# A change to a kernel

A Trainium2 kernel in Tile for eight cores. Each change is traced through the code before it is run; then its result is given, and at the end why.

## The inputs

From the reference program:

~~~python
kernel_name = 'mk_xattn_ffn_d1_seqx_r8_9e0a65'
~~~

The reference program's inputs, by name, type and shape, before any split over the cores:

~~~text
x: bfloat16 [32, 56, 256]
ctx_1024: bfloat16 [32, 1500, 128]
L0_xattn_Wq: bfloat16 [256, 256]
L0_xattn_bq: bfloat16 [256]
L0_xattn_Wk: bfloat16 [128, 256]
L0_xattn_bk: bfloat16 [256]
L0_xattn_Wv: bfloat16 [128, 256]
L0_xattn_bv: bfloat16 [256]
L0_xattn_Wkv_dca: bfloat16 [128, 512]
L0_xattn_bkv_dca: bfloat16 [512]
L0_xattn_qn_w: bfloat16 [16]
L0_xattn_qn_b: bfloat16 [16]
L0_xattn_kn_w: bfloat16 [16]
L0_xattn_kn_b: bfloat16 [16]
L0_xattn_kn_dca_w: bfloat16 [16]
L0_xattn_kn_dca_b: bfloat16 [16]
L0_xattn_Wo: bfloat16 [256, 256]
L0_xattn_bo: bfloat16 [256]
L0_ffn_Wr: bfloat16 [256, 32]
L0_ffn_Wg: bfloat16 [32, 256, 176]
L0_ffn_Wu: bfloat16 [32, 256, 176]
L0_ffn_Wd: bfloat16 [32, 176, 256]
L0_ffn_Wsg: bfloat16 [256, 704]
L0_ffn_Wsu: bfloat16 [256, 704]
L0_ffn_Wsd: bfloat16 [704, 256]
L0_ffn_Wse: bfloat16 [256, 1]
~~~

## The kernel

This version passes the check below. Parts that the changes do not touch are left out, as marked.

~~~python
import numpy as np
import contextlib
import ml_dtypes
import concourse.bass as bass
from concourse import mybir
BF = mybir.dt.bfloat16
F32 = mybir.dt.float32
AF = mybir.ActivationFunctionType
ALU = mybir.AluOpType
AX = mybir.AxisListType
ALL8 = ("core_a", "core_b", "hbm")
G8 = [list(range(8))]
# ... lines 13 to 18 left out
def bc(ap, axis, n):
    sh = list(ap.shape)
    sh[axis] = n
    return ap.broadcast_to(sh)
# ... lines 23 to 37 left out
    for hf in range(2):
# ... lines 39 to 48 left out
    for hf in range(2):
        rep[8 * hf + p // 16, hf, p] = 1
    put("rep", rep.reshape(32, 256))
    first = off
# ... lines 53 to 55 left out
    cross = ok[:, None] * ((a[:, None] == 0) & (a[None, :] == 1))
# ... lines 57 to 64 left out
def kernel(tc, ins, outs):
    nc = tc.nc
    V, S, T, P = nc.vector, nc.scalar, nc.tensor, nc.gpsimd
    ET = mybir.EngineType
    W = {k.replace("L0_xattn_", "").replace("L0_ffn_", ""): v for k, v in ins.items()}
# ... lines 70 to 75 left out
    with contextlib.ExitStack() as es:
        cp = es.enter_context(tc.tile_pool(name="cp", bufs=1))
        wp = es.enter_context(tc.tile_pool(name="wp", bufs=2))
        ps_s = es.enter_context(tc.tile_pool(name="ps_s", bufs=2, space=bass.MemoryType.PSUM))
        ps_z = es.enter_context(tc.tile_pool(name="ps_z", bufs=1, space=bass.MemoryType.PSUM))
# ... lines 81 to 83 left out
        def wps(shape, dt=F32):
            return ps_w.tile(shape, dt, tag="w", name="w")
        def bps_(shape, dt=F32):
            return ps_b.tile(shape, dt, tag="b", name="b")
        def sps(shape, dt=F32):
            return ps_s.tile(shape, dt, tag="s", name="s")
        def mm(out_, lhsT, rhs, start, stop):
            T.matmul(out_, lhsT, rhs, start=start, stop=stop, skip_group_check=True)
        ctx = ins["ctx_1024"]
        xj = ins["x"][:, :, :].rearrange("(i a r) t c -> r a t i c", r=8, a=2)
        xt = cp.tile([128, 2, 256], BF, name="xt")
        C = cp.tile([128, NB], BF, name="C")
        Wq_t = cp.tile([128, 2, 256], BF, name="Wq_t")
        Wcat = cp.tile([128, 4, 256], BF, name="Wcat")
        Wo_t = cp.tile([128, 2, 256], BF, name="Wo_t")
        braw = cp.tile([128, 8], BF, name="braw")
        nvec = cp.tile([128, 4], BF, name="nvec")
        rows = cp.tile([1, 3, 256], BF, name="rows")
        yT = cp.tile([128, 4, 1536], BF, name="yT")
        yd = cp.tile([128, 128], BF, name="yd")
        wl = cp.tile([128, 8], BF, name="wl")
# ... lines 105 to 111 left out
        def cc(name, rows_=128):
            o, n = cols[name]
            return C[0:rows_, o : o + n]
# ... lines 115 to 118 left out
        eps6 = cp.tile([128, 1], F32, name="eps6")
# ... lines 120 to 122 left out
        mhalf = cp.tile([128, 1], F32, name="mhalf")
        V.memset(mhalf[:], -0.5)
        onesr = cp.tile([1, 128], BF, name="onesr")
# ... lines 126 to 135 left out
        P.dma_start(out=Wcat[:, 0, :], in_=W["Wk"][:, :])
        P.dma_start(out=Wcat[:, 1, :], in_=W["Wv"][:, :])
# ... lines 138 to 145 left out
        for hf, nm in ((0, "bk"), (1, "bv")):
            b2 = W[nm][:].rearrange("(h two d) -> two h d", two=2, d=16)
            P.dma_start(out=braw[:, hf : hf + 1], in_=b2[0].unsqueeze(2))
        P.dma_start(out=C[:, 0:nfirst], in_=cst_d[:, 0:nfirst])
        P.dma_start(out=Wq_t[:], in_=W["Wq"][:, :].rearrange("(k p) n -> p k n", p=128))
        P.dma_start(out=rows[:, 0, :], in_=W["bq"][:].unsqueeze(0))
# ... lines 152 to 166 left out
        def late_loads_2():
# ... lines 168 to 170 left out
            for hf, nm in ((0, "bk"), (1, "bv")):
                b2 = W[nm][:].rearrange("(h two d) -> two h d", two=2, d=16)
# ... lines 173 to 199 left out
        csc = cp.tile([128, 3], F32, name="csc")
        ident = cc("ident")
        identf = cp.tile([128, 128], F32, name="identf")
# ... lines 203 to 207 left out
        xln = cp.tile([128, 2, 256], BF, name="xln")
        xlT = cp.tile([128, 2, 2, 128], BF, name="xlT")
        def input_ln(i, norm=True):
            V.bn_stats(st[:, i], xt[:, i, :])
            V.bn_aggr(mv[:, i], st[:, i])
            P.tensor_scalar(rs[:, i : i + 1], mv[:, i, 1:2], 1e-5, None, op0=ALU.add)
            P.tensor_tensor(rs[:, i : i + 1], rs[:, i : i + 1], mhalf[:], ALU.pow)
            if norm:
                V.tensor_scalar(xln[:, i, :], xt[:, i, :], mv[:, i, 0:1], rs[:, i : i + 1], op0=ALU.subtract, op1=ALU.mult)
# ... lines 217 to 226 stand in the diff
        flag_i = cp.tile([1, 1], mybir.dt.int32, name="flag_i")
        def coefs():
            V.scalar_tensor_tensor(nsq[:], qab[:], 16.0 / BOUND_SQ, qab[:], op0=ALU.mult, op1=ALU.mult)
            for _ in range(2):
                V.tensor_tensor(nsq[:, 0], nsq[:, 0], nsq[:, 0], ALU.mult)
        def coefs_max():
            nps = bps_([128, 4])
            mm(nps[:], eighth[:], nsq[:].rearrange("p a b -> p (a b)"), True, True)
            V.reduce_max(nmax[:], nps[:], axis=AX.X)
            V.tensor_scalar(ffc[:], nmax[:], 1.0, None, op0=ALU.is_lt)
# ... lines 237 to 241 left out
        def xl_transpose(J, alloc):
            tp = alloc([128, 2, 128], BF)
            for k in range(2):
                T.transpose(tp[:, k, :], xln[:, J, 128 * k : 128 * k + 128], ident)
            V.tensor_copy(xlT[:, J], tp[:])
        def head_ln_1(dst, src, mm_, n, fast):
            V.reduce_sum(mm_[:, 0], src, axis=AX.X)
            V.scalar_tensor_tensor(dst, bc(mm_[:, 0].unsqueeze(2), 2, 16), -1.0 / 16, src, op0=ALU.mult, op1=ALU.add)
            sq = wp.tile([128, n, 16], F32, tag="hsq", name="hsq", bufs=1)
            if fast:
                S.activation(sq[:], dst, AF.Square)
            else:
                P.tensor_tensor(sq[:], dst, dst, ALU.mult)
            return sq
        def head_ln_2(dst, mm_, sq, fast):
            vv = mm_[:, 1]
            V.reduce_sum(vv, sq[:], axis=AX.X)
            if not fast:
                yield
            S.activation(vv, vv, AF.Ln, bias=eps6[:], scale=1.0 / 16)
            S.activation(vv, vv, AF.Exp, scale=-0.5)
            if not fast:
                yield
            V.tensor_tensor(dst, dst, bc(vv.unsqueeze(2), 2, 16), ALU.mult)
        def build_q(m, j0, nj, h4, eng):
            J = j0 // 2
            src = tqs[:, J, :, j0 % 2 : j0 % 2 + nj, 0:56]
            if eng is S:
                S.activation(QB[m][:, :, j0 : j0 + nj, h4, :], src, AF.Identity, bias=qmask[:, 2 + m, h4 : h4 + 1], scale=qmask[:, m, h4 : h4 + 1])
                return
            eng.tensor_scalar(QB[m][:, :, j0 : j0 + nj, h4, :], src, qmask[:, m, h4 : h4 + 1], qmask[:, 2 + m, h4 : h4 + 1], op0=ALU.mult, op1=ALU.add)
        def q_path(J, alloc, fast=False):
            qps = alloc([128, 16, 16])
            q2 = qps[:].rearrange("p a b -> p (a b)")
            for k in range(2):
                mm(q2, xlT[:, J, k, :], Wq_t[:, k, :], k == 0, False)
            mm(q2, onesr[0:1, :], rows[:, 0, :], False, True)
            sq = head_ln_1(qn[:, J], qps[:], hmq[:, J], 16, fast)
            yield
            yield from head_ln_2(qn[:, J], hmq[:, J], sq, fast)
            yield
            tq = alloc([128, 2, 128])
            for k in range(2):
                T.transpose(tq[:, k, :], qn[:, J, 8 * k : 8 * k + 8, :].rearrange("p a b -> p (a b)"), identf[:])
            dst = tqs[:, J].rearrange("p k a t -> p k (a t)")
            if fast:
                S.activation(dst, tq[:], AF.Copy)
            else:
                V.tensor_copy(dst, tq[:])
            yield
        kst = {}
        def k_alloc(j):
            kst[j] = dict(
# ... lines 295 to 305 stand in the diff
            for q in range(nt):
                mm(kp[m * q : m * q + m], w2[:, m * q : m * q + m], yT[:, j, 512 * c : 512 * c + 512], True, True)
        def k_post(j, c, hf, evac, sqeng, kp):
            d = kst[j]
            cs = slice(512 * c, 512 * c + 512)
            kc, sq = d["kc"], d["sq"]
            if evac == "v":
                V.tensor_scalar(kc[:, hf, cs], kp, bT[:, hf : hf + 1], None, op0=ALU.add)
            else:
                S.activation(kc[:, hf, cs], kp, AF.Identity, bias=bT[:, hf : hf + 1])
            if sqeng == "p":
                P.tensor_tensor(sq[:, hf, cs], kc[:, hf, cs], kc[:, hf, cs], ALU.mult)
            elif sqeng == "v":
                V.tensor_tensor(sq[:, hf, cs], kc[:, hf, cs], kc[:, hf, cs], ALU.mult)
            else:
                S.activation(sq[:, hf, cs], kp, AF.Square, bias=bT[:, hf : hf + 1])
        def k_var(j, chunks, alloc=wps):
            d = kst[j]
            o_ = cols["blkv"][0]
            vp = alloc([128, 512])
            d["vp"] = vp
            for hf in range(2):
                for n_, c in enumerate(chunks):
                    mm(vp[32 * n_ : 32 * n_ + 32, :], C[:, o_ + 32 * hf : o_ + 32 * hf + 32], d["sq"][:, hf, 512 * c : 512 * c + 512], hf == 0, hf == 1)
        def k_rstd(j, chunks):
            d = kst[j]
            lnv = wp.tile([96, 512], F32, tag="lnv", name="lnv", bufs=1)
            rstd = wp.tile([96, 512], BF, tag="rstd", name="rstd")
            d["rstd"] = rstd
            r = 32 * len(chunks)
            S.activation(lnv[0:r], d["vp"][0:r], AF.Ln, bias=eps6[0:r, :])
            S.activation(rstd[0:r], lnv[0:r], AF.Exp, scale=-0.5)
        def k_rep(j, chunks):
            d = kst[j]
            d["rep"] = wp.tile([128, 2, 1536], BF, tag="rep", name="rep", bufs=1)
            for n_, c in enumerate(chunks):
                for hf in range(2):
                    src = d["rstd"][32 * n_ + 8 * hf : 32 * n_ + 8 * hf + 8, :]
                    nc.sync.dma_start(out=d["rep"][:, hf, 512 * c : 512 * c + 512], in_=bc(src.unsqueeze(1), 1, 16))
        def kn_alloc(j):
            kst[j]["kn"] = wp.tile([128, 2, 1536], BF, tag="kn", name="kn")
        def k_mul(j, c, hf, eng):
# ... lines 348 to 350 left out
            cs = slice(512 * c, 512 * c + 512)
            eng.tensor_tensor(d["kn"][:, hf, cs], d["kc"][:, hf, cs], d["rep"][:, hf, cs], ALU.mult)
        def v_unit(j, u, eng="v", nt=4):
            vb = Vb[j % 2]
            t = 2 * u
            vp = wps([128, 2, 256])
            for i in range(2):
                m = 128 // nt
# ... lines 359 to 372 stand in the diff
            P.tensor_copy(Vb[i][:, 11, :, 16:32], bc(bc(csc[:, 1:2].unsqueeze(2), 1, 16), 2, 16))
        stile, ptile, ztile, zfull = {}, {}, {}, {}
        def keep_clock(n):
            for _ in range(n):
                mm(zfull[0][:, 224:512], warm[:, 0:128], warm[:, 0:288], False, False)
        def qk(j, t, shift=None):
            s = sps([128, 2, 512])
            stile[j, t] = s
            if shift:
                for rg in range(2):
# ... lines 383 to 388 left out
        def ex(j, t, guard=True):
            p = wp.tile([128, 2, 448], BF, tag="p", name="p", bufs=4)
            ptile[j, t] = p
            S.activation(p[:], stile[j, t][:, :, 0:448], AF.Exp, scale=ffc[:, 0:1] if guard and j == 0 else 1.0)
        def pv(j, t):
            vb, p = Vb[j % 2], ptile[j, t]
            if t == 0:
                zfull[0] = ps_z.tile([128, 512], F32, tag="z", name="z")
                ztile[j] = zfull[0][:, 0:224].rearrange("p (i q) -> p i q", i=4)
            z = ztile[j]
            for i in range(4):
                rg, hf = i // 2, i % 2
# ... lines 401 to 430 stand in the diff
            for j in range(4):
# ... lines 432 to 443 stand in the diff
        def startup():
            k_alloc(0)
            kp = [wps([128, 512]) for _ in range(2)]
            wk_prep(0)
            wk_prep(1)
            V.bn_stats(st[:, 0], xt[:, 0, :])
            V.bn_aggr(mv[:, 0], st[:, 0])
            P.tensor_copy(identf[:], ident)
            S.activation(rs[:, 0:1], mv[:, 0, 1:2], AF.Ln, bias=eps5[:])
# ... lines 453 to 467 left out
            k_var(0, (0,), lambda sh: ps_z.tile(sh, F32, tag="z", name="z"))
# ... lines 469 to 496 left out
            for h4 in range(4):
                build_q(0, 1, 1, h4, P)
            P.memset(zs[:, :, :, 56:64], 1.0)
            P.memset(zs[:, :, :, 120:128], 1.0)
        startup()
        xBf = cp.tile([128, 2, 256], F32, name="xBf")
        wlo = cp.tile([128, 8, 128], BF, name="wlo")
        wlf = cp.tile([128, 8], F32, name="wlf")
# ... lines 505 to 525 stand in the diff
                dst.rearrange("p (hf rg g d) -> p rg hf g d", hf=2, rg=2, g=4),
                zt[:, :, :, 0:16].rearrange("p (rg hf) g d -> p rg hf g d", rg=2),
# ... lines 528 to 571 stand in the diff
        hTall = cp.tile([128, 2, 2, 128], BF, name="hTall")
        hlT = cp.tile([128, 2, 128], BF, name="hlT")
        sgate = cp.tile([128, 2], F32, name="sgate")
        wfull = cp.tile([128, 32], BF, name="wfull")
        ev = cp.tile([128, 8, 288], BF, name="ev")
        CT = cp.tile([128, 8, 128], BF, name="CT")
        base = cp.tile([128, 32], BF, name="base")
        xeT = cp.tile([128, 2, 128], BF, name="xeT")
        pw = cp.tile([32, 2, 128], BF, name="pw")
        flag2 = cp.tile([1, 1], mybir.dt.int32, name="flag2")
        flag3 = cp.tile([1, 1], mybir.dt.int32, name="flag3")
        act = cp.tile([88, 2, 8, 128], BF, name="act")
        am = cp.tile([88, 2, 128], BF, name="am")
        ye = cp.tile([128, 256], BF, name="ye")
        yall = cp.tile([128, 8, 256], BF, name="yall")
        fin = cp.tile([128, 2, 256], BF, name="fin")
        fall = cp.tile([128, 2, 8, 256], BF, name="fall")
# ... lines 589 to 647 stand in the diff
            V.max(m8[:], lg[:, 0:32])
            V.tensor_scalar(hb[:, J, 256:288], lg[:, 0:32], m8[:, 3:4], csc[:, 2:3], op0=ALU.is_ge, op1=ALU.mult)
            with tc.collective(replica_groups=G8, shared_outs=[ev[:]], sems=1) as cl:
# ... lines 651 to 670 stand in the diff
            V.tensor_copy(mo[:, 0:8, :], ev[:, :, bass.ds(pid_v * 4 + 256, 4)])
            if J:
# ... lines 673 to 679 stand in the diff
                mm(pp[:, 0 : r + 1, :], cc("cross"), bc(mo[:, r : r + 1, :], 1, r + 1), False, r == 7 and J == 0)
                if r < 7:
# ... lines 682 to 691 stand in the diff
                mm(pt[:, 0, :], mk[:, r, :], wlo[:, r, :], False, r == 7 and J == 0)
# ... lines 693 to 717 stand in the diff
            S.activation(th[:, 0:n], gp, AF.Tanh, scale=0.5)
            V.scalar_tensor_tensor(th[:, 0:n], th[:, 0:n], 1.0, gp, op0=ALU.add, op1=ALU.mult)
            V.tensor_tensor(dst, th[:, 0:n], up, ALU.mult)
        def cmat(alloc):
            exm = cc("expand", 32)
            for q in range(2):
# ... lines 724 to 737 stand in the diff
                for i, w_ in enumerate((Wg, Wu)):
# ... lines 739 to 756 stand in the diff
                T.matmul(cpz[:], CT[:, k, :], yall[:, k, :], start=(k == 0), stop=(k == 7))
            V.tensor_tensor(x1[:, J, :], cpz[:], x1[:, J, :], ALU.add)
            yield
        def shared_mm(J, f0, nf, gu):
            for i, w_ in enumerate((Wsg, Wsu)):
                for f in range(nf):
                    for k in range(2):
                        mm(gu[0:88, i, 128 * f : 128 * f + 128], w_[:, k, 88 * (f0 + f) : 88 * (f0 + f) + 88], hTall[:, J, k, :], k == 0 and f == 0 and (i == 0 or nf == 4), k == 1)
# ... lines 765 to 772 left out
        def put_out(J):
            with tc.collective(replica_groups=G8, shared_outs=[fall[:, J]], sems=1) as cl:
                (rsem,) = cl.sems
                cl.remote_dma_broadcast_einops(fall[:, J], fin[:, J, :], remote_sem=rsem, repeat="R p f -> S p R f")
                cl.wait_inc(rsem, 16, acquire=[fall[:, J]])
            for a in range(2):
                nc.sync.dma_start(out=oj[a, J], in_=fall[64 * a : 64 * a + 56, J])
        def shared_steps(J, alloc):
# ... lines 781 to 788 stand in the diff
            ones_b = cp.tile([128, 128], BF, name="ones_b")
            P.memset(ones_b[:], 1.0)
            for J in range(2):
                input_ln(J)
                xl_transpose(J, bps_)
                for _ in q_path(J, bps_):
                    pass
                for m in range(2):
                    for h4 in range(4):
# ... lines 798 to 800 left out
            def scr():
                return wp.tile([128, 448], F32, tag="p", name="mx", bufs=4)
# ... lines 803 to 814 left out
            for rg in range(2):
                sd = dca_qk(rg, bps_)
# ... lines 817 to 819 left out
                sh = wps([128, 448])
                for j in range(4):
                    mm(sh[32 * j : 32 * j + 32, :], ones_b[0:112, 0:32], diag_neg(j % 2, j), True, True)
                V.tensor_tensor(mx[:], mx[:], sh[:], ALU.add)
                S.activation(pd[:, rg, :], mx[:], AF.Exp)
            for J in range(2):
                for _ in dca_out(J):
                    pass
            for j in range(4):
# ... lines 829 to 835 stand in the diff
                for c in range(3):
# ... lines 837 to 843 stand in the diff
                    for rg in range(2):
                        if t == 0:
                            V.tensor_copy(mx2[rg][:], stile[j, t][:, rg, 0:448])
                        else:
                            V.tensor_tensor(mx2[rg][:], mx2[rg][:], stile[j, t][:, rg, 0:448], ALU.max)
                dms = []
                for rg in range(2):
                    col_max(mx2[rg], 1)
                    dms.append(diag_neg(rg, 0))
# ... lines 853 to 856 left out
                take_z(j)
                if j % 2:
                    yield j // 2
        def run(*gs):
            for g in gs:
                for _ in g:
                    pass
        sched = {}
# ... lines 865 to 948 stand in the diff
            shared_mm(1, 4 * q, 4, gu)
            gus.append(gu)
        for q in range(2):
            shared_glu(1, 4 * q, 4, gus[q])
        shared_down(1, wps)
        put_out(1)
        every = [ET.PE, ET.Activation, ET.DVE, ET.Pool, ET.SP]
        rare = nc.values_load(flag3[0:1, 0:1], engines=every, min_val=0, max_val=1)
        with tc.If(rare > 0):
# ... lines 958 to 976 stand in the diff
~~~

## The check

Each version is built for the chip and then run in the instruction-level simulator with its race detector on. The run must end, and the outputs must be finite and agree with the reference within bounds. A version can fail by a data race, a semaphore race, a deadlock, NaN or inf, wrong values, a read of memory that it has not written, or a refusal by the build. The simulator fills memory that was never written with NaN and refuses most reads of bytes that still belong to an earlier tile. Tile gives a tile its slot at its first write; tiles of one tag take their slots in the order in which the code first writes them, while other ready work may be reordered; a deadlock over slots is found when the kernel is built.

## Change 1, to the kernel above

~~~diff
--- before.py
+++ after.py
@@ -217,10 +217,11 @@
         def bias_cols(bps):
             mm(bps[:], cc("cent"), braw[:, 0:2], True, True)
             V.tensor_copy(bT[:], bps[:])
-        qn = cp.tile([128, 2, 16, 16], F32, name="qn")
+        qn = cp.tile([128, 3, 16, 16], F32, name="qn")
         QB = [cp.tile([128, 2, 4, 4, 56], BF if m == 0 else F32, name="QB%d" % m) for m in range(2)]
         hmq = cp.tile([128, 2, 2, 16], F32, name="hmq")
-        tqs = cp.tile([128, 2, 2, 2, 64], F32, name="tqs")
+        tk = cp.tile([128, 6, 128], F32, name="tk")
+        tqs = tk[:, 0:4, :].rearrange("p (j k) (a t) -> p j k a t", j=2, a=2)
         nsq = cp.tile([128, 2, 2], F32, name="nsq")
         nmax = cp.tile([128, 1], F32, name="nmax")
         ffc = cp.tile([128, 1], F32, name="ffc")
@@ -295,11 +296,10 @@
                 kc=wp.tile([128, 2, 1536], BF, tag="kc", name="kc"),
                 sq=wp.tile([128, 2, 1536], BF, tag="sq", name="sq", bufs=1),
             )
-        def k_unit(j, c, hf, evac, sqeng, kp=None, nt=4):
-            if kp is None:
-                kp = wps([128, 512])[:]
+        def k_unit(j, c, hf, evac, sqeng, nt=4):
+            kp = wps([128, 512])[:]
             k_mm(j, c, hf, kp, nt)
-            k_post(j, c, hf, evac, sqeng, kp)
+            return lambda: k_post(j, c, hf, evac, sqeng, kp)
         def k_mm(j, c, hf, kp, nt=1):
             w2 = WKm[:, 8 * hf : 8 * hf + 8, :].rearrange("p a b -> p (a b)")
             m = 128 // nt
@@ -359,14 +359,16 @@
                 for q in range(nt):
                     mm(vp[m * q : m * q + m, i, :], yT[:, j, 128 * (t + i) + m * q : 128 * (t + i) + m * q + m], WVm[:].rearrange("p a b -> p (a b)"), True, True)
             vv = vp[:].rearrange("p u (h d) -> p u h d", d=16)
-            if t < 10:
-                if eng == "v":
-                    V.tensor_copy(vb[:, t : t + 2, :, 0:16], vv)
+            def evac():
+                if t < 10:
+                    if eng == "v":
+                        V.tensor_copy(vb[:, t : t + 2, :, 0:16], vv)
+                    else:
+                        S.activation(vb[:, t : t + 2, :, 0:16], vv, AF.Copy)
                 else:
-                    S.activation(vb[:, t : t + 2, :, 0:16], vv, AF.Copy)
-            else:
-                V.tensor_copy(vb[:, t, :, 0:16], vv[:, 0])
-                V.tensor_scalar(vb[:, t + 1, :, 0:16], vv[:, 1], csc[:, 1:2], None, op0=ALU.mult)
+                    V.tensor_copy(vb[:, t, :, 0:16], vv[:, 0])
+                    V.tensor_scalar(vb[:, t + 1, :, 0:16], vv[:, 1], csc[:, 1:2], None, op0=ALU.mult)
+            return evac
         def vinit(i, lo, hi):
             P.memset(Vb[i][:, lo:hi, :, 16:32], 1.0)
         def vinit_last(i):
@@ -401,30 +403,10 @@
                 for g in range(4):
                     mm(z[32 * g : 32 * g + 32, i, :], vb[:, t, hf * 8 + rg * 4 + g, :], p[:, rg, 224 * hf + 56 * g : 224 * hf + 56 * g + 56], t == 0 and i == 0, t == 11)
         vd = cp.tile([128, 16, 32], F32, name="vd")
-        kd = cp.tile([128, 16, 16], F32, name="kd")
-        hmd = cp.tile([128, 2, 16], F32, name="hmd")
-        ydT = cp.tile([128, 128], BF, name="ydT")
-        kdT = cp.tile([128, 2, 128], F32, name="kdT")
+        hm2 = cp.tile([128, 2, 32], F32, name="hm2")
+        xyT = cp.tile([128, 3, 128], BF, name="xyT")
+        kdT = tk[:, 4:6, :]
         pd = cp.tile([128, 2, 448], F32, name="pd")
-        def dca_prep():
-            yp_ = bps_([128, 128], BF)
-            T.transpose(yp_[:], yd[:], ident)
-            V.tensor_copy(ydT[:], yp_[:])
-            P.memset(vd[:, :, 16:32], 1.0)
-            yield
-            kv = bps_([128, 2, 256])
-            mm(kv[:], ydT[:], Wcat[:, 2:4, :], True, False)
-            mm(kv[:, 0, :], onesr[0:1, 0:128], rows[:, 2, :], False, True)
-            V.tensor_copy(vd[:, :, 0:16], kv[:, 1, :].rearrange("p (h d) -> p h d", d=16))
-            sq_ = head_ln_1(kd[:], kv[:, 0, :].rearrange("p (h d) -> p h d", d=16), hmd, 16, False)
-            yield
-            yield from head_ln_2(kd[:], hmd, sq_, False)
-            yield
-            kt = bps_([128, 2, 128])
-            for k in range(2):
-                T.transpose(kt[:, k, :], kd[:, 8 * k : 8 * k + 8, :].rearrange("p a b -> p (a b)"), identf[:])
-            V.tensor_copy(kdT[:], kt[:])
-            yield
         def dca_qk(rg, alloc):
             sd = alloc([128, 448])
             r = slice(64 * rg, 64 * rg + 64)
@@ -432,12 +414,12 @@
                 for hf in range(2):
                     mm(sd[32 * j : 32 * j + 32, 224 * hf : 224 * hf + 224], kdT[r, hf, 32 * j : 32 * j + 32], QB[1][r, hf, j].rearrange("p a b -> p (a b)"), True, True)
             return sd
-        def dca_pv(z, j):
+        def dca_pv(zd, j):
             r = slice(32 * j, 32 * j + 16)
             for i in range(4):
                 rg, hf = i // 2, i % 2
                 for g in range(4):
-                    mm(z[32 * g : 32 * g + 32, i, :], vd[r, hf * 8 + rg * 4 + g, :], pd[r, rg, 224 * hf + 56 * g : 224 * hf + 56 * g + 56], True, True)
+                    mm(zd[32 * g : 32 * g + 32, j % 2, i, :], vd[r, hf * 8 + rg * 4 + g, :], pd[r, rg, 224 * hf + 56 * g : 224 * hf + 56 * g + 56], True, True)
         zs = cp.tile([128, 2, 4, 128], F32, name="zs")
         cxd = cp.tile([128, 2, 256], F32, name="cxd")
         x1 = cp.tile([128, 2, 256], F32, name="x1")
@@ -505,21 +487,78 @@
         def chain(*gs):
             for g in gs:
                 yield from g
-        def q1_steps():
+        def early_steps():
             V.tensor_scalar(xln[:, 1, :], xt[:, 1, :], mv[:, 1, 0:1], rs[:, 1:2], op0=ALU.subtract, op1=ALU.mult)
-            yield
-            xl_transpose(1, bps_)
-            yield
-            yield from q_path(1, bps_)
-            for m, j0 in ((0, 2), (1, 0), (1, 2)):
+            yield 2
+            tp = bps_([128, 3, 128], BF)
+            for k in range(2):
+                T.transpose(tp[:, k, :], xln[:, 1, 128 * k : 128 * k + 128], ident)
+            T.transpose(tp[:, 2, :], yd[:], ident)
+            yield 1
+            V.tensor_copy(xyT[:], tp[:])
+            P.memset(vd[:, :, 16:32], 1.0)
+            yield 3
+            qk_ = bps_([128, 2, 256])
+            for k in range(2):
+                mm(qk_[:, 0, :], xyT[:, k, :], Wq_t[:, k, :], k == 0, False)
+            mm(qk_[:, 0, :], onesr[0:1, :], rows[:, 0, :], False, True)
+            mm(qk_[:, 1, :], xyT[:, 2, :], Wcat[:, 2, :], True, False)
+            mm(qk_[:, 1, :], onesr[0:1, 0:128], rows[:, 2, :], False, True)
+            yield 1
+            n2 = qn[:, 1:3].rearrange("p j h d -> p (j h) d")
+            sq = head_ln_1(n2, qk_[:].rearrange("p j (h d) -> p (j h) d", d=16), hm2, 32, False)
+            yield 3
+            vps = bps_([128, 256])
+            mm(vps[:], xyT[:, 2, :], Wcat[:, 3, :], True, True)
+            vv = hm2[:, 1]
+            V.reduce_sum(vv, sq[:], axis=AX.X)
+            yield 1
+            V.tensor_copy(vd[:, :, 0:16], vps[:].rearrange("p (h d) -> p h d", d=16))
+            S.activation(vv, vv, AF.Ln, bias=eps6[:], scale=1.0 / 16)
+            S.activation(vv, vv, AF.Exp, scale=-0.5)
+            bvf = cp.tile([128, 2], F32, name="bvf")
+            V.tensor_tensor(bvf[:], braw[:, 4:6], braw[:, 6:8], ALU.add)
+            bvs = cp.tile([128, 2, 2], BF, name="bvs")
+            V.tensor_copy(bvs[:, 0, :], bvf[:])
+            V.tensor_tensor(bvs[:, 1, :], bvf[:], bvs[:, 0, :], ALU.subtract)
+            yield 3
+            V.tensor_tensor(n2, n2, bc(vv.unsqueeze(2), 2, 16), ALU.mult)
+            bops = bps_([128, 256])
+            for i in range(2):
+                for k in range(2):
+                    T.matmul(bops[:], bc(bvs[:, i, k : k + 1], 1, 128), Wo_t[:, k, :], start=(k == 0 and i == 0), stop=False)
+            T.matmul(bops[:], onesr[0:1, :], rows[:, 1, :], start=False, stop=True)
+            yield 1
+            V.tensor_tensor(xBf[:], bc(bops[:].unsqueeze(1), 1, 2), xt[:], ALU.add)
+            yield 3
+            tq = bps_([128, 4, 128])
+            for k in range(4):
+                T.transpose(tq[:, k, :], n2[:, 8 * k : 8 * k + 8, :].rearrange("p a b -> p (a b)"), identf[:])
+            yield 1
+            V.tensor_copy(tk[:, 2:6, :], tq[:])
+            yield 2
+            V.tensor_copy(wlf[:], wl[:])
+            for n_, (m, j0) in enumerate(((1, 0), (1, 2))):
                 for h4 in range(4):
                     build_q(m, j0, 2, h4, P)
+                    V.scalar_tensor_tensor(wlo[:, 4 * n_ + h4, :], cc("same"), wlf[:, 4 * n_ + h4 : 4 * n_ + h4 + 1], cc("cross"), op0=ALU.mult, op1=ALU.add)
                     if h4 % 2:
-                        yield
-        def normalise(zsrc, dst, alloc):
+                        yield 2
+            for h4 in range(4):
+                build_q(0, 2, 2, h4, P)
+            yield 1
+            for rg in range(2):
+                sd = dca_qk(rg, bps_)
+                yield 1
+                S.activation(pd[:, rg, :], sd[:], AF.Exp)
+                yield 3
+            yield from dca_out(0)
+        def norm_t(zsrc, alloc):
             zt = alloc([128, 4, 4, 32])
             for i in range(4):
                 T.transpose(zt[:, i].rearrange("p a b -> p (a b)"), zsrc[:, i, :], identf[:])
+            return zt
+        def norm_div(zt, dst):
             rd = wp.tile([128, 4, 4], F32, tag="rd", name="rd")
             V.reciprocal(rd[:], zt[:, :, :, 16])
             V.tensor_tensor(
@@ -528,44 +567,17 @@
                 bc(rd[:].rearrange("p (rg hf) g -> p rg hf g", rg=2).unsqueeze(4), 4, 16),
                 ALU.mult,
             )
-        def dca_rest():
-            sd0 = dca_qk(0, bps_)
-            yield
-            S.activation(pd[:, 0, :], sd0[:], AF.Exp)
-            sd1 = dca_qk(1, wps)
-            yield
-            S.activation(pd[:, 1, :], sd1[:], AF.Exp)
-            yield
-            for J in range(2):
-                yield from dca_out(J)
         def dca_out(J):
+            zd = bps_([128, 2, 4, 56])
             for a in range(2):
-                zd = bps_([128, 4, 56])
                 dca_pv(zd, 2 * J + a)
-                V.tensor_copy(zs[:, 1, :, 64 * a : 64 * a + 56], zd[:])
-                yield
-            normalise(zs[:, 1], cxd[:, J, :], bps_)
-            yield
-        def bias_steps():
-            bvf = cp.tile([128, 2], F32, name="bvf")
-            V.tensor_tensor(bvf[:], braw[:, 4:6], braw[:, 6:8], ALU.add)
-            bvs = cp.tile([128, 2, 2], BF, name="bvs")
-            V.tensor_copy(bvs[:, 0, :], bvf[:])
-            V.tensor_tensor(bvs[:, 1, :], bvf[:], bvs[:, 0, :], ALU.subtract)
-            yield
-            bops = bps_([128, 256])
-            for i in range(2):
-                for k in range(2):
-                    T.matmul(bops[:], bc(bvs[:, i, k : k + 1], 1, 128), Wo_t[:, k, :], start=(k == 0 and i == 0), stop=False)
-            T.matmul(bops[:], onesr[0:1, :], rows[:, 1, :], start=False, stop=True)
-            V.tensor_tensor(xBf[:], bc(bops[:].unsqueeze(1), 1, 2), xt[:], ALU.add)
-            yield
-        def wlo_steps():
-            V.tensor_copy(wlf[:], wl[:])
-            for r in range(8):
-                V.scalar_tensor_tensor(wlo[:, r, :], cc("same"), wlf[:, r : r + 1], cc("cross"), op0=ALU.mult, op1=ALU.add)
-                if r % 2:
-                    yield
+            yield 1
+            V.tensor_copy(zs[:, 1].rearrange("p i (a t) -> p i a t", a=2)[:, :, :, 0:56], zd[:].rearrange("p a i t -> p i a t"))
+            yield 3
+            zt = norm_t(zs[:, 1], bps_)
+            yield 1
+            norm_div(zt, cxd[:, J, :])
+            yield 3
         hb = cp.tile([128, 2, 288], BF, name="hb")
         hf32 = cp.tile([128, 256], F32, name="hf32")
         hl = cp.tile([128, 256], BF, name="hl")
@@ -589,59 +601,69 @@
         def take_z(j):
             a = j % 2
             V.tensor_copy(zs[:, 0, :, 64 * a : 64 * a + 56], ztile[j])
-        def post(J, alloc):
+        ln2 = cp.tile([128, 2, 3], F32, name="ln2")
+        def lo_part(J):
+            V.tensor_scalar(hf32[:], x1[:, J, :], ln2[:, J, 0:1], ln2[:, J, 2:3], op0=ALU.subtract, op1=ALU.mult)
+            V.tensor_tensor(hl[:], hf32[:], hb[:, J, 0:256], ALU.subtract)
+        def post(J, alloc, lo):
             cf = wp.tile([128, 256], F32, tag="cf", name="cf", bufs=1)
-            normalise(zs[:, 0], cf[:], alloc)
+            zt = norm_t(zs[:, 0], alloc)
+            yield 1
+            norm_div(zt, cf[:])
+            cs_ = wp.tile([128, 2, 256], BF, tag="cs", name="cs", bufs=1)
             V.tensor_tensor(cf[:], cf[:], cxd[:, J, :], ALU.add)
-            cs_ = wp.tile([128, 2, 256], BF, tag="cs", name="cs", bufs=1)
             V.tensor_copy(cs_[:, 0], cf[:])
             V.tensor_tensor(cs_[:, 1], cf[:], cs_[:, 0], ALU.subtract)
-            yield
-            yield
+            yield 3
             ct = alloc([128, 4, 128], BF)
             for k in range(4):
                 T.transpose(ct[:, k, :], cs_[:, k // 2, 128 * (k % 2) : 128 * (k % 2) + 128], ident)
+            yield 1
             cT = wp.tile([128, 4, 128], BF, tag="cT", name="cT", bufs=1)
             V.tensor_copy(cT[:], ct[:])
-            yield
+            yield 3
             ap_ = alloc([128, 256])
             for k in range(4):
                 T.matmul(ap_[:], cT[:, k, :], Wo_t[:, k % 2, :], start=(k == 0), stop=(k == 3))
+            yield 1
             V.tensor_tensor(x1[:, J, :], ap_[:], xBf[:, J, :], ALU.add)
             st2 = wp.tile([128, 6], F32, tag="st2", name="st2")
-            mv2 = wp.tile([128, 2], F32, tag="mv2", name="mv2")
             V.bn_stats(st2[:], x1[:, J, :])
-            V.bn_aggr(mv2[:], st2[:])
-            yield
-            r2 = wp.tile([128, 1], F32, tag="r2", name="r2")
-            P.tensor_scalar(r2[:], mv2[:, 1:2], 1e-5, None, op0=ALU.add)
-            P.tensor_tensor(r2[:], r2[:], mhalf[:], ALU.pow)
-            V.tensor_scalar(hb[:, J, 0:256], x1[:, J, :], mv2[:, 0:1], r2[:, 0:1], op0=ALU.subtract, op1=ALU.mult)
-            V.tensor_scalar(hf32[:], x1[:, J, :], mv2[:, 0:1], r2[:, 0:1], op0=ALU.subtract, op1=ALU.mult)
-            yield
-            ht = alloc([128, 2, 128], BF)
+            V.bn_aggr(ln2[:, J, 0:2], st2[:])
+            P.tensor_scalar(ln2[:, J, 2:3], ln2[:, J, 1:2], 1e-5, None, op0=ALU.add)
+            P.tensor_tensor(ln2[:, J, 2:3], ln2[:, J, 2:3], mhalf[:], ALU.pow)
+            yield 2
+            V.tensor_scalar(hb[:, J, 0:256], x1[:, J, :], ln2[:, J, 0:1], ln2[:, J, 2:3], op0=ALU.subtract, op1=ALU.mult)
+            if lo:
+                lo_part(J)
+            yield 3
+            ht = alloc([128, 4, 128], BF)
             for k in range(2):
                 T.transpose(ht[:, k, :], hb[:, J, 128 * k : 128 * k + 128], ident)
-            V.tensor_copy(hTall[:, J], ht[:])
-            V.tensor_tensor(hl[:], hf32[:], hb[:, J, 0:256], ALU.subtract)
-            yield
-        def gate(lcol, J, scale):
+            if lo:
+                for k in range(2):
+                    T.transpose(ht[:, 2 + k, :], hl[:, 128 * k : 128 * k + 128], ident)
+            yield 1
+            V.tensor_copy(hTall[:, J], ht[:, 0:2])
+            if lo:
+                V.tensor_copy(hlT[:], ht[:, 2:4])
+            yield 3
+        def gate(lcol, J):
             e1 = wp.tile([128, 1], F32, tag="e1", name="e1")
             V.tensor_scalar(e1[:], lcol, -80.0, None, op0=ALU.max)
+            yield 2
             S.activation(e1[:], e1[:], AF.Exp, scale=-1.0)
-            V.tensor_scalar(e1[:], e1[:], 1.0, 1.0 / scale, op0=ALU.add, op1=ALU.mult)
+            yield 2
+            V.tensor_scalar(e1[:], e1[:], 1.0, 2.0, op0=ALU.add, op1=ALU.mult)
             V.reciprocal(sgate[:, J : J + 1], e1[:])
+        done = set()
         def choose(J, alloc):
-            ht = alloc([128, 2, 128], BF)
-            for k in range(2):
-                T.transpose(ht[:, k, :], hl[:, 128 * k : 128 * k + 128], ident)
-            V.tensor_copy(hlT[:], ht[:])
-            yield
             lp = alloc([128, 33])
             for k in range(2):
                 T.matmul(lp[:], hTall[:, J, k, :], Wr_t[:, k, :], start=(k == 0), stop=False)
             for k in range(2):
                 T.matmul(lp[:], hlT[:, k, :], Wr_t[:, k, :], start=False, stop=(k == 1))
+            yield 1
             lg = wp.tile([128, 33], F32, tag="lg", name="lg")
             V.tensor_copy(lg[:], lp[:])
             m8 = wp.tile([128, 8], F32, tag="m8", name="m8")
@@ -651,20 +673,20 @@
                 (rsem,) = cl.sems
                 cl.remote_dma_broadcast_einops(ev[:], hb[:, J, :], remote_sem=rsem, repeat="R p f -> S p R f")
                 cl.wait_inc(rsem, 16, acquire=[ev[:]])
-            yield
             nm = wp.tile([128, 2], F32, tag="nm", name="nm")
             V.tensor_scalar(nm[:, 0:1], m8[:, 0:1], -1.0, None, op0=ALU.mult)
+            yield 2
             e_ = wp.tile([128, 32], F32, tag="e_", name="e_")
             S.activation(e_[:], lg[:, 0:32], AF.Exp, bias=nm[:, 0:1])
             if J == 0:
-                gate(lg[:, 32:33], 0, 0.5)
-            yield
+                yield from gate(lg[:, 32:33], 0)
+            yield 2
             V.tensor_tensor(e_[:], e_[:], hb[:, J, 256:288], ALU.mult)
             V.reduce_sum(nm[:, 1:2], e_[:], axis=AX.X)
             V.tensor_scalar(nm[:, 1:2], nm[:, 1:2], 0.5, None, op0=ALU.max)
             V.reciprocal(nm[:, 1:2], nm[:, 1:2])
             V.tensor_scalar(wfull[:], e_[:], nm[:, 1:2], None, op0=ALU.mult)
-            yield
+            yield 1
         def route(J, alloc):
             mk = ev[:, :, 256:288]
             mo = wp.tile([128, 9, 4], BF, tag="mo", name="mo")
@@ -673,7 +695,11 @@
                 V.tensor_copy(mo[:, 8, :], base[:, bass.ds(pid_v * 4, 4)])
             ng = wp.tile([128, 8, 4], F32, tag="ng", name="ng")
             V.tensor_scalar(ng[:], mo[:, 0:8, :], -4096.0, 4096.0, op0=ALU.mult, op1=ALU.add)
-            yield
+            if J == 0:
+                bt = wp.tile([128, 32], F32, tag="bt", name="bt")
+                V.reduce_sum(bt[:], mk.rearrange("p r e -> p e r"), axis=AX.X)
+                V.tensor_copy(base[:], bt[:])
+            yield 1
             pp = alloc([128, 8, 4])
             mm(pp[:], cc("tri"), mo[:, 0:8, :], True, False)
             for r in range(8):
@@ -682,10 +708,11 @@
                     mm(pp[:, r + 1 : 8, :], cc("samecross"), bc(mo[:, r : r + 1, :], 1, 7 - r), False, False)
             if J:
                 mm(pp[:], cc("onesv"), bc(mo[:, 8:9, :], 1, 8), False, True)
+            yield 1
             V.tensor_tensor(ng[:], ng[:], pp[:], ALU.add)
             sel = wp.tile([128, 32, 32], BF, tag="sel", name="sel", bufs=1)
             V.tensor_tensor(sel[:], bc(ng[:].rearrange("p a b -> p (a b)").unsqueeze(2), 2, 32), bc(cc("iota").unsqueeze(1), 1, 32), ALU.is_equal)
-            yield
+            yield 1
             pt = alloc([32, 2, 128])
             mm(pt[:, 0, :], hb[:, J, 256:288], cc("tri"), True, False)
             for r in range(8):
@@ -693,25 +720,26 @@
             if J:
                 mm(pt[:, 0, :], base[:], cc("onesv"), False, True)
             mm(pt[:, 1, :], wfull[:], ident, False, True)
+            yield 1
             V.tensor_copy(pw[:], pt[:])
-            yield
+            done.add("pw")
+            yield 1
+            xp = alloc([128, 2, 128])
             for k in range(2):
-                xp = alloc([128, 128])
                 for r in range(8):
-                    mm(xp[:], ev[:, r, 128 * k : 128 * k + 128], sel[:, 4 * r : 4 * r + 4, :].rearrange("p a b -> p (a b)"), r == 0, r == 7)
-                V.tensor_copy(xeT[:, k, :], xp[:])
-                yield
-            if J == 0:
-                bt = wp.tile([128, 32], F32, tag="bt", name="bt")
-                V.reduce_sum(bt[:], mk.rearrange("p r e -> p e r"), axis=AX.X)
-                V.tensor_copy(base[:], bt[:])
-                cn = alloc([128, 32])
-                mm(cn[:], cc("onesv"), base[:], True, True)
-                mn = wp.tile([1, 1], F32, tag="mn", name="mn")
-                V.tensor_reduce(mn[:], cn[0:1, :], axis=AX.X, op=ALU.min)
-                V.tensor_scalar(flag2[:], mn[:], 32.0, None, op0=ALU.is_lt)
-                V.tensor_tensor(flag3[:], flag2[:], flag_i[:], ALU.max)
-                yield
+                    mm(xp[:, k, :], ev[:, r, 128 * k : 128 * k + 128], sel[:, 4 * r : 4 * r + 4, :].rearrange("p a b -> p (a b)"), r == 0, r == 7)
+            yield 1
+            V.tensor_copy(xeT[:], xp[:])
+            yield 1
+        def room():
+            cn = bps_([128, 32])
+            mm(cn[:], cc("onesv"), base[:], True, True)
+            yield 1
+            mn = wp.tile([1, 1], F32, tag="mn", name="mn")
+            V.tensor_reduce(mn[:], cn[0:1, :], axis=AX.X, op=ALU.min)
+            V.tensor_scalar(flag2[:], mn[:], 32.0, None, op0=ALU.is_lt)
+            V.tensor_tensor(flag3[:], flag2[:], flag_i[:], ALU.max)
+            yield 1
         def glu(dst, gp, up):
             n = gp.shape[-1]
             th = wp.tile([88, 512], F32, tag="th", name="th", bufs=2)
@@ -724,14 +752,16 @@
                 wb = alloc([128, 4, 128])
                 for k in range(4):
                     mm(wb[:, k, :], exm[:, 128 * (4 * q + k) : 128 * (4 * q + k) + 128], pw[:, 1, :], True, True)
+                yield 1
                 wbs = wp.tile([128, 4, 128], F32, tag="wbs", name="wbs", bufs=1)
                 S.activation(wbs[:].rearrange("p a b -> p (a b)"), wb[:].rearrange("p a b -> p (a b)"), AF.Copy)
-                yield
+                yield 1
                 pb = alloc([128, 4, 128])
                 for k in range(4):
                     mm(pb[:, k, :], exm[:, 128 * (4 * q + k) : 128 * (4 * q + k) + 128], pw[:, 0, :], True, True)
+                yield 1
                 V.scalar_tensor_tensor(CT[:, 4 * q : 4 * q + 4, :], pb[:], csc[:, 0:1], wbs[:], op0=ALU.is_equal, op1=ALU.mult)
-                yield
+                yield 1
         def experts(J, alloc):
             gu = alloc([88, 2, 2, 128])
             for f in range(2):
@@ -739,18 +769,20 @@
                     for e in range(4):
                         for k in range(2):
                             mm(gu[:, i, f, 32 * e : 32 * e + 32], w_[:, e, k, 88 * f : 88 * f + 88], xeT[:, k, 32 * e : 32 * e + 32], k == 0 and e == 0 and i == 0 and f == 0, k == 1)
+            yield 1
             glu(am[:].rearrange("p a b -> p (a b)"), gu[:, 0].rearrange("p a b -> p (a b)"), gu[:, 1].rearrange("p a b -> p (a b)"))
-            yield
+            yield 1
             yp = alloc([128, 256])
             for f in range(2):
                 for e in range(4):
                     mm(yp[32 * e : 32 * e + 32, :], am[:, f, 32 * e : 32 * e + 32], Wd[:, e, f, :], f == 0, f == 1)
+            yield 1
             V.tensor_scalar(ye[:], yp[:], 0.5, None, op0=ALU.mult)
             with tc.collective(replica_groups=G8, shared_outs=[yall[:]], sems=1) as cl:
                 (rsem,) = cl.sems
                 cl.remote_dma_broadcast_einops(yall[:], ye[:], remote_sem=rsem, repeat="R p f -> S p R f")
                 cl.wait_inc(rsem, 16, acquire=[yall[:]])
-            yield
+            yield 1
         def combine(J, alloc):
             cpz = alloc([128, 256])
             for k in range(8):
@@ -781,8 +813,9 @@
             for f0 in range(0, 8, 2):
                 gu = alloc([88, 2, 256])
                 shared_mm(J, f0, 2, gu)
+                yield 1
                 shared_glu(J, f0, 2, gu)
-                yield
+                yield 3
         def slow_attention():
             kst.clear()
             q_coefs()
@@ -829,7 +862,7 @@
                 k_alloc(j)
                 for c in range(3):
                     for hf in range(2):
-                        k_unit(j, c, hf, "v", "v", nt=1)
+                        k_unit(j, c, hf, "v", "v", nt=1)()
                 k_var(j, (0, 1, 2))
                 k_rstd(j, (0, 1, 2))
                 k_rep(j, (0, 1, 2))
@@ -837,7 +870,7 @@
                     for hf in range(2):
                         k_mul(j, c, hf, V)
                 for u in range(6):
-                    v_unit(j, u, nt=1)
+                    v_unit(j, u, nt=1)()
                 mx2 = [scr(), scr()]
                 for t in range(12):
                     qk(j, t)
@@ -865,84 +898,102 @@
         def at(i, f, *a):
             sched.setdefault(i, []).append((f, a))
         units = [(c, hf) for c in range(3) for hf in range(2)]
-        at(0, v_unit, 0, 0)
-        at(0, k_var, 0, (1, 2))
-        at(1, k_rstd, 0, (1, 2))
-        at(1, k_rep, 0, (1, 2))
+        def k_rstd_rep(j, chunks):
+            k_rstd(j, chunks)
+            k_rep(j, chunks)
+        def k_var_unit(j, chunks):
+            k_var(j, chunks)
+            return lambda: k_rstd_rep(j, chunks)
+        def pre(i, f, *a):
+            early.setdefault(i, []).append((f, a))
+        early = {}
+        units = [(c, hf) for c in range(3) for hf in range(2)]
+        at(0, k_var_unit, 0, (1, 2))
         at(1, late_loads_1)
-        at(1, v_unit, 0, 1)
+        for u, i in enumerate((0, 1, 3, 5, 7, 9)):
+            at(i, v_unit, 0, u)
         for u in range(4):
-            at(2 + 2 * (u // 2), k_mul, 0, 1 + u // 2, u % 2, V)
-        for u, i in ((2, 4), (3, 6), (4, 8), (5, 10)):
-            at(i, v_unit, 0, u)
+            pre(3 + 2 * (u // 2), k_mul, 0, 1 + u // 2, u % 2, V)
         at(2, vinit, 1, 0, 11)
         at(2, vinit_last, 1)
-        at(2, input_ln, 1, False)
-        at(1, k_alloc, 1)
-        for (c, hf), i in zip(units, (1, 2, 3, 3, 5, 6)):
+        pre(3, input_ln, 1, False)
+        for (c, hf), i in zip(units, (1, 2, 2, 3, 4, 4)):
             at(i, k_unit, 1, c, hf, "v", "p")
         for j in range(1, 4):
             b0 = 12 * (j - 1)
-            if j > 1:
-                at(b0 - 5, k_alloc, j)
+            at(1 if j == 1 else b0 - 6, k_alloc, j)
             for u, (c, hf) in enumerate(units):
                 if j > 1:
-                    at(b0 - 5 + 2 * u, k_unit, j, c, hf, "v", "p")
+                    at(b0 - 5 + 2 * u, k_unit, j, c, hf, "vvavva"[u], "p")
                 at(b0 + 12 + 2 * u, v_unit, j, u)
-                at(b0 + 10 + c, k_mul, j, c, hf, V)
-            at(b0 + 7, k_var, j, (0, 1, 2))
-            at(b0 + 8, k_rstd, j, (0, 1, 2))
-            at(b0 + 8, k_rep, j, (0, 1, 2))
+                pre(b0 + 11 + c, k_mul, j, c, hf, V)
+            at(b0 + 7, k_var_unit, j, (0, 1, 2))
         at(2, late_loads_2)
         at(5, late_loads_3)
         at(9, late_loads_4)
         at(33, lambda: S.preload_act_table_set("exp_and_others"))
-        def idle(n):
-            for _ in range(n):
-                yield
-        b1 = chain(q1_steps(), dca_rest())
-        b1b = chain(dca_prep(), bias_steps(), wlo_steps())
-        b2 = chain(post(0, bps_), choose(0, bps_), route(0, bps_), cmat(bps_), experts(0, bps_), idle(3), combine(0, bps_))
-        b3 = shared_steps(0, wps)
+        class Stream:
+            def __init__(self, first, gen):
+                self.when, self.gen = first, gen
+            def poke(self, slot):
+                if slot >= self.when:
+                    n = next(self.gen, None)
+                    self.when = slot + n if n else 1 << 30
+        def shared_cmat():
+            while "h" not in done:
+                yield 1
+            yield from shared_steps(0, wps)
+            while "pw" not in done:
+                yield 1
+            yield from cmat(wps)
+        def late_steps():
+            yield from post(0, bps_, True)
+            done.add("h")
+            yield from choose(0, bps_)
+            yield from dca_out(1)
+            yield from route(0, bps_)
+            yield from room()
+            yield from experts(0, bps_)
+        streams = [Stream(2 * 4, early_steps()), Stream(2 * 27 + 1, late_steps()), Stream(2 * 30 + 1, shared_cmat())]
         tiles = [(j, t) for j in range(4) for t in range(12)]
         for i, (j, t) in enumerate(tiles):
             ex(j, t)
+            for f, a in early.get(i, []):
+                f(*a)
+            if t == 1 and j:
+                take_z(j - 1)
+            for st_ in streams:
+                st_.poke(2 * i)
             if i + 1 < 48:
                 qk(*tiles[i + 1])
             if t == 0 and j:
                 pv(j - 1, 11)
-                take_z(j - 1)
             elif t == 2:
                 pv(j, 0)
                 pv(j, 1)
             elif t > 2:
                 pv(j, t - 1)
             for f, a in sched.get(i, []):
-                f(*a)
-            if t >= 2:
-                keep_clock(2)
-            if 3 <= i < 26:
-                next(b1, None)
-                if i % 2 or i > 22:
-                    next(b1b, None)
-            elif i == 26:
-                run(b1, b1b)
-            if i >= 26:
-                next(b2, None)
-            if i >= 35 and i % 2:
-                next(b3, None)
+                g = f(*a)
+                if callable(g):
+                    early.setdefault(i + 1, []).insert(0, (g, ()))
+            for st_ in streams:
+                st_.poke(2 * i + 1)
         pv(3, 11)
+        for f, a in early.get(48, []):
+            f(*a)
         take_z(3)
-        c1 = post(1, wps)
+        c1 = post(1, sps, False)
         for _ in c1:
-            next(b2, None)
-        run(b2, b3)
+            next(streams[1].gen, None)
+            next(streams[2].gen, None)
+        run(streams[1].gen, streams[2].gen, combine(0, bps_))
         shared_down(0, bps_)
         put_out(0)
         lps = wps([128, 1])
         for k in range(2):
             mm(lps[:], hTall[:, 1, k, :], Wr_t[:, k, 32:33], k == 0, k == 1)
-        gate(lps[:], 1, 0.5)
+        run(gate(lps[:], 1))
         gus = []
         for q in range(2):
             gu = sps([128, 2, 512])
@@ -958,19 +1009,24 @@
             unsafe = nc.values_load(flag_i[0:1, 0:1], engines=every, min_val=0, max_val=1)
             with tc.If(unsafe > 0):
                 for J in slow_attention():
-                    run(post(J, wps))
+                    run(post(J, wps, J == 0))
                     if J == 0:
-                        run(choose(0, wps), route(0, wps), cmat(wps), experts(0, wps), combine(0, wps))
+                        run(choose(0, wps), route(0, wps), room(), cmat(wps), experts(0, wps), combine(0, wps))
                     else:
                         lps = wps([128, 1])
                         for k in range(2):
                             mm(lps[:], hTall[:, 1, k, :], Wr_t[:, k, 32:33], k == 0, k == 1)
-                        gate(lps[:], 1, 0.5)
+                        run(gate(lps[:], 1))
                     run(shared_steps(J, wps))
                     shared_down(J, wps)
                     put_out(J)
             more = nc.values_load(flag2[0:1, 0:1], engines=every, min_val=0, max_val=1)
             with tc.If(more > 0):
+                lo_part(1)
+                ht = wps([128, 2, 128], BF)
+                for k in range(2):
+                    T.transpose(ht[:, k, :], hl[:, 128 * k : 128 * k + 128], ident)
+                V.tensor_copy(hlT[:], ht[:])
                 run(choose(1, wps), route(1, wps), cmat(wps), experts(1, wps), combine(1, wps))
                 shared_down(1, wps)
                 put_out(1)
~~~

### Trace

**Step 1. The hunks, in order.**
- `qn` grows to 3 slabs. `tqs` becomes a view of `tk[:, 0:4]`, and `kdT` is later `tk[:, 4:6]`.
- `k_unit` and `v_unit` return their evacuations as closures. PSUM tag `w` tiles stay live into the next iteration.
- `dca_prep` goes. `hm2` and `xyT` replace `hmd` and `ydT`. `dca_pv` writes `zd[32 * g : 32 * g + 32, j % 2, i, :]`.
- `early_steps` merges the Q half 1, DCA key, bias and `wlo` work, using tag `b`.
- `normalise` splits in two. `dca_out` uses one `zd` of `[128, 2, 4, 56]` for both `a`.
- `post`, `gate`, `choose`, `route`, `cmat`, `experts` and `shared_steps` yield slot counts. `ln2`, `lo_part`, `room` and `done` are new.
- The main loop gets `early` and `Stream`. `take_z` moves to t == 1 and `keep_clock` goes.
- The tail uses `sps` for `post(1)`. The rare path recomputes `hl`.

**Step 2. Storage views.** `tk` is 6·128·4 = 3072 bytes, equal to the old `tqs` (2048) plus `kdT` (1024). `tk[:, 2:6, :]` takes blocks (J=1, k=0,1) and then the two key blocks. `n2[:, 8 * k : 8 * k + 8]` with k = 0..3 yields query blocks 0,1 and then key blocks 0,1, so the indices agree. `hsq` with n = 32 is 2048 bytes, growth of 1 KiB. Growth is small and the total cannot be formed from the printed lines.

**Step 3. Deferred k units.** Is `kst[1]` read before it exists? In `sched[1]`, `k_unit(1, 0, 0)` comes before `k_alloc(1)`. `k_mm` touches only `WKm`, `yT` and `kp`; `k_post` runs from `early[2]`, after `k_alloc(1)`. Closed. `sq` has one buffer: `k_var(0,(1,2))` is issued at i = 0, and `sq(1)` is first written at i = 2. For j = 2, `sched[7]` holds `k_var_unit(1)` ahead of `k_unit(2,...)`, and the write comes in `early[8]`. Closed by that order.

**Step 4. Slots of tag `w`.** Could three pending tiles deadlock? `startup` holds two at once, so there are at least two buffers. At i = 4 two k units issue, and `early[5]` evacuates both in reverse order. Each evacuation depends by data only on its own matmuls and on SBUF, never on a later `w` tile. No cycle shows. The same holds for `wb`, `pb` and `gu` in stream 3, each consumed before its stream's next tile.

**Step 5. Producers before attention uses them.** `k_mul(0, 1, ·)` is at `early[3]`, and `qk(0,4)` is issued later in i = 3. For j = 1, `k_mul(1,0,·)` is at `early[11]`, ahead of `qk(1,0)` in that iteration. `v_unit(0,1)` at i = 1 evacuates in `early[2]`; `pv(0,2)` is at i = 3. A middle trip: `v_unit(2,3)` at i = 30 evacuates in `early[31]`, before `pv(2,6)`. The last: `v_unit(3,5)` at i = 46 evacuates in `early[47]`, before `pv(3,10)`. All hold.

**Step 6. `take_z`.** `pv(j-1, 11)` is at t = 0, `take_z(j-1)` at t = 1, and the next `z` tile is first written at t = 2. `take_z(1)` falls at i = 25; `post(0)` starts at slot 55. Good.

**Step 7. Early stream slots.** Starting at 8: `xln` 8, `tp` 10, `xyT` 11, `qk_` 14, norm 15, `vps` 18, `bvf` 19, `bops` 22, `xBf` 23, `tq` 26, `tk` 27, `build_q` m=1 at 29 to 35, `QB[0]` at 37, `dca_qk` 38 and 42, `zd` 46, `zs` 47, `zt` 50, `cxd` 51. `QB[0]` for j = 2 is written at i = 18, before `qk(2,0)` at i = 23. `cxd[:, 0]` precedes slot 55. `input_ln(1)` is at i = 3, before slot 8. The late-load bodies are left out, but each use here is no earlier than every load call the old order put ahead of it: `yd` at i = 5, formerly 3; `Wcat` at 7, formerly 5; `bvf` at slot 19, after `sched[9]`.

**Step 8. Late stream.** `post(0)` runs 55 to 73, `choose` 73 to 83, `dca_out(1)` 83 to 91, `route` from 91 with `pw` at 95. `post(1)` starts after slot 95, so `cxd[:, 1]` has its writer. `shared_cmat` waits on `done`; the later `run(streams[1].gen, streams[2].gen, ...)` finishes the setter first. No endless wait.

**Step 9. Accumulation flags.** In `qk_`, group 1's start clears bank bits after group 0 has ended; the Trainium skill's PSUM page says bits are cleared, not data, so group 0's values remain. `xp` with k = 0, then 1, is the same case.

**Step 10. `dca_out`, by hand.** For J = 0: `zd` is 2·4·56·4 = 1792 bytes, one bank. `for a in range(2): dca_pv(zd, 2 * J + a)` has no evacuation between. In `dca_pv`, `r = slice(32 * j, 32 * j + 16)`: a = 0 contracts partitions 0–15, row tile 0; a = 1 contracts partitions 32–47, row tile 32. Both write `zd[32 * g : 32 * g + 32, ...]`, the same bank and the same four quadrants, at columns 0–223 and 224–447.

Does anything order the last matmuls of a = 0 against the first of a = 1? The old code took a fresh `bps_` tile per `a` and copied it out. Now both are PE writes into one tile, with queue order only. The Trainium skill's PSUM page says different row tiles cannot access one bank at the same time, that software must synchronise them, and that it measured the collision error. Its TensorE page says matmuls on different row groups start about 4 ns apart. With 56 columns per matmul, (a=0, i=3, g=0) can still be writing quadrant 0 when (a=1, i=0, g=0) starts there. Completion in program order does not stop the overlap.

Elsewhere the printed code keeps row tiles apart: `qk` allocates `[128, 2, 512]`, a bank per `rg`, and `dca_qk` takes a tile per `rg`. J = 1 repeats the fault with row tiles 64 and 96.

**Step 11. Remaining places.** `gate` with `2.0` equals the old `1.0 / scale`. In the rare path, `lo_part(1)` writes `hl` before its transposes. The `zs` copy has three free dims on both sides and one PSUM operand, so it is legal.

**Step 12. Weighing.** Ordering, slots and values hold in the printed lines. The open fault is two row tiles writing one PSUM bank in `dca_out`, met at slot 46 on the main path with no wait between. The forecast is a PSUM bank conflict reported as a data race; the doubt is whether the check models concurrency between row tiles.

Verdict before the run: it fails with a data race (chance of passing: 30 in 100).

### Result

The version failed with a data race.

~~~text
concourse.bass_interp.WorkerRaceCondition: Worker process crashed during simulation: 1 (exit code 1), 2 (exit code 1), 3 (exit code 1), 4 (exit code 1), 5 (exit code 1), 6 (exit code 1), 7 (exit code 1), 8 (exit code 1)
Worker 1 raised bass_rust.PsumBankConflict: PSUM bank conflict (core 0): PE WRITE(b_1279) and the earlier PE WRITE(b_1279) both use PSUM bank 7, partitions 0-31, and nothing orders them: the earlier instruction is PE instruction #1358 and engine PE is only synchronized with PE instructions through #1241. PSUM collision: two Tensor Engine matmuls from different row tiles (stationary operands at SBUF partitions 0 and 32, tiling mode 32x32) write the same PSUM bank quadrant (partitions 0-31 and 0-31) without ordering. The PE array runs different row tiles of one tiling mode concurrently; on trn2  [cut]
Prior Instruction I-1292 :  PE Matmult out=[dt.float32@b_1279_set+168:[[448, 32], [1, 56]]] in=[dt.float32@pd_209_set+672:[[896, 16], [1, 56]], dt.float32@vd_206_set+384:[[512, 16], [1, 32]]] start_tensor_calc=True stop_tensor_calc=True tile_size=(32, 32) tile_position=(0, 0)  layer=timed_kernel
Current Instruction I-1296 :  PE Matmult out=[dt.float32@b_1279_set+224:[[448, 32], [1, 56]]] in=[dt.float32@pd_209_set+28672:[[896, 16], [1, 56]], dt.float32@vd_206_set+16384:[[512, 16], [1, 32]]] start_tensor_calc=True stop_tensor_calc=True tile_size=(32, 32) tile_position=(32, 0)  layer=timed_kernel
Prior Instruction Traceback:
File "kernel.py", line 966, in kernel
st_.poke(2 * i)
File "kernel.py", line 940, in poke
n = next(self.gen, None)
File "kernel.py", line 555, in early_steps
yield from dca_out(0)
File "kernel.py", line 573, in dca_out
dca_pv(zd, 2 * J + a)
~~~

## Trying a fix

Step 10 found this fault: instructions I-1292 and I-1296 are its a = 0 and a = 1 writes into `b_1279`, bank 7, partitions 0-31, row tiles 0 and 32 (`pd` partition 32 is offset 28672). A repair must put the evacuation between them; J = 1 shares the lines.

~~~diff
--- before.py
+++ after.py
@@ -420,5 +420,5 @@
                 rg, hf = i // 2, i % 2
                 for g in range(4):
-                    mm(zd[32 * g : 32 * g + 32, j % 2, i, :], vd[r, hf * 8 + rg * 4 + g, :], pd[r, rg, 224 * hf + 56 * g : 224 * hf + 56 * g + 56], True, True)
+                    mm(zd[32 * g : 32 * g + 32, i, :], vd[r, hf * 8 + rg * 4 + g, :], pd[r, rg, 224 * hf + 56 * g : 224 * hf + 56 * g + 56], True, True)
         zs = cp.tile([128, 2, 4, 128], F32, name="zs")
         cxd = cp.tile([128, 2, 256], F32, name="cxd")
@@ -569,10 +569,10 @@
             )
         def dca_out(J):
-            zd = bps_([128, 2, 4, 56])
             for a in range(2):
+                zd = bps_([128, 4, 56])
                 dca_pv(zd, 2 * J + a)
-            yield 1
-            V.tensor_copy(zs[:, 1].rearrange("p i (a t) -> p i a t", a=2)[:, :, :, 0:56], zd[:].rearrange("p a i t -> p i a t"))
-            yield 3
+                yield 1
+                V.tensor_copy(zs[:, 1, :, 64 * a : 64 * a + 56], zd[:])
+                yield 1
             zt = norm_t(zs[:, 1], bps_)
             yield 1
~~~

Each row tile now has its own `zd`. If both share a buffer, the second first write waits for the copy out of the first; otherwise the banks differ. The four yields of one slot sum to the old 1 + 3, so `zt` stays at slot 50 and `cxd` at 51, before `post(0)` at 55; the late stream keeps its slots too. No space is added. The main risk is a second fault after slot 46, which the stopped run never reached. Chance of passing: 82 in 100.

The patched version passed the check.

The pass confirms that separating the two row tiles' writes was enough, for both values of `J`. It cures the fault; the patched version was not run on a chip. "A repair must put the evacuation between them" is too strong: two live tiles, in two banks, would also do. Given up are the merged `zd` and its single copy, and, if tag `b` has one buffer, the second matmuls wait for the first copy.

## Why change 1 failed

The deciding rule is on the PSUM page of the Trainium skill: different row tiles of one tiling mode may not write one bank and quadrant at the same time, and software must order them. Before the change, each `a` had its own `[128, 4, 56]` tile, copied out before the next; a reused slot had to wait for that copy.

A chip can be harmed too: the page measured error 1004 at 4 or more fp32 columns per matmul, and these have 56. This kernel was not run on a chip.

The trace in hindsight. Step 10 decided it, by running both trips of `for a in range(2)` and comparing the row tiles that meet in one bank. Step 7's slot 46 agrees with the traceback through `poke(2 * i)`.

The result settles step 12's doubt: the checker does model concurrency between row tiles. Step 7 rested on the left-out late-load bodies and step 4 on an unprinted buffer count for tag `w`. The failing version got past the build, where a deadlock over slots would have been found, so step 4's conclusion held for it. The patched version leaves the loads and tag `w` as they were and keeps the slots of the later steps; its pass bears out both steps. The failing run stopped before J = 1, with row tiles 64 and 96; the patched version mends it through the same lines.

To carry over. When a change merges small-K matmul outputs into one PSUM tile, compare the start partitions of the contraction slices: if they fall in different row tiles of one tiling mode and the outputs share a bank and quadrant, queue order on the PE is not enough, even for disjoint columns.
